# A change to a kernel

A Trainium2 kernel in raw Bass. Each change is traced through the code before it is run; then its result is given, and at the end why.

## The inputs

From the reference program:

~~~python
kernel_name = 'mk_decoder_preln_d1_seqx_r8_863f4c'
~~~

The reference program's inputs, by name, type and shape:

~~~text
x: float32 [64, 64, 128]
ctx_1024: float32 [64, 64, 128]
L0_attn_W_in: float32 [256, 128]
L0_attn_b_in: float32 [256]
L0_attn_W_s: float32 [128, 128]
L0_attn_b_s: float32 [128]
L0_attn_W_o: float32 [128, 128]
L0_attn_b_o: float32 [128]
L0_ffn_router_w: float32 [7, 128]
L0_ffn_routing_bias: float32 [7]
L0_ffn_sw1: float32 [352, 128]
L0_ffn_sw2: float32 [128, 352]
L0_ffn_sw3: float32 [352, 128]
L0_ffn_ew1: float32 [7, 352, 128]
L0_ffn_ew2: float32 [7, 128, 352]
L0_ffn_ew3: float32 [7, 352, 128]
~~~

## The kernel

This version passes the check below. Parts that the changes do not touch are left out, as marked.

~~~python
from contextlib import ExitStack
import numpy as np
import concourse.bass as bass
from concourse import mybir
F32 = mybir.dt.float32
F32R = mybir.dt.float32r
BF16 = mybir.dt.bfloat16
I32 = mybir.dt.int32
U32 = mybir.dt.uint32
ALU = mybir.AluOpType
ACT = mybir.ActivationFunctionType
AX_X = mybir.AxisListType.X
P = 128
NSEQ, T, D = 64, 64, 128
TOK = NSEQ * T
NT = TOK // P
CT = 4
NC = NT // CT
CW = CT * P
NE = 7
SH = NE
HID = 352
KC = 3
KW = [128, 128, HID - 256]
NS = (TOK - NE) // P + NE
# ... lines 26 to 29 left out
CAP = TOK + P
TABLE = NE * CAP + (NS - NT) * P
EPS = 1e-5
BIG = 1e30
class Track:
    def __init__(self, sem):
        self.sem, self.n = sem, 0
    def __call__(self, ins, by=1):
        self.n += by
        ins.then_inc(self.sem, by)
        return (self.sem, self.n)
def after(eng, *marks):
    for m in marks:
        if m is not None:
            eng.wait_ge(m[0], m[1])
def program(nc, x, ctx, ctxT, w_gT, w_v, b_in, w_sT, b_s, w_oT, b_o, router, r_bias, w13, w2, out):
    pe, dve, act, pool, sp = nc.tensor, nc.vector, nc.scalar, nc.gpsimd, nc.sync
    stack = ExitStack()
    with stack:
        def sem(name):
            return stack.enter_context(nc.semaphore(name))
        def sb(name, shape, dt=F32, at=stack, side=None):
            return at.enter_context(nc.sbuf_tensor(name, shape, dt, side=side))
        pe_done, dve_done, act_done, pool_done = (Track(sem(n)) for n in ("pe_done", "dve_done", "act_done", "pool_done"))
        bank = [stack.enter_context(nc.psum_tensor(f"bank{i}", [P, 512], F32)) for i in range(8)]
        def load(eng, dst, src, name):
            s = sem(name)
            eng.dma_start(dst, src).then_inc(s, 16)
# ... lines 58 to 60 left out
        dist = nc.dram_tensor("dist", [NSEQ, T, T], F32, kind="Internal").ap()
        routed = nc.dram_tensor("routed", [TABLE, ROW], F32, kind="Internal").ap()
        xr = sb("xr", [P, NT, D])
# ... lines 64 to 66 left out
        minus_r = sb("minus_r", [P, P], F32R)
        w2_sb = sb("w2_sb", [P, NE + 1, KC, D])
        rt = sb("rt", [P, NE + 1])
        ident = sb("ident", [P, P])
        iota_i = sb("iota_i", [P, P], I32)
        iota_f = sb("iota_f", [P, P])
# ... lines 73 to 81 left out
        x_in = [load(sp, xr[:, c * CT:(c + 1) * CT, :], rows(x)[:, c * CT:(c + 1) * CT, :], f"x_in{c}") for c in range(1)]
        cn = sb("cn", [P, NT, D])
        bounds = sb("bounds", [P, 2, NT])
        def fetch_table(func):
            act_done(act.activation(scratch[:, :], ident[0:1, 0:1], func))
            after(act, (act_done.sem, act_done.n))
# ... lines 88 to 90 left out
        m_ident = pool_done(pool.affine_select(out=ident[:, :], in_=ident[:, :], compare_op=ALU.not_equal, fill=1.0,
                                               base=0, pattern=[[-1, P]], channel_multiplier=1))
# ... lines 93 to 117 left out
        Q = NSEQ
# ... lines 119 to 121 left out
        dd = sb("dd", [P, HT2, T], at=early, side="right")
# ... lines 123 to 125 left out
        W = sb("W", [P, HT2 + 1])
        swap = sb("swap", [P, P])
        both = sb("both", [P, Q], BF16)
        crossing = sb("crossing", [P, T])
        mirror = sb("mirror", [P, 4])
        pool_done(pool.memset(R[:, 0, :], BIG))
        pool_done(pool.memset(R[:, 1:, 0:1], BIG))
        pool_done(pool.memset(W[:, 0:1], 1.0))
        after(pool, m_iota)
# ... lines 135 to 141 stand in the diff
            for t in range(CT):
# ... lines 143 to 157 stand in the diff
            w_g = sb("w_g", [P, D], at=st)
            w_val = sb("w_val", [P, D], at=st)
            w_s = sb("w_s", [P, D], at=st)
            w_sv = sb("w_sv", [P, D], at=st)
            w_o = sb("w_o", [P, D], at=st)
            bias = sb("bias", [P, 6], at=st)
            bo = sb("bo", [P, D], at=st)
            bo_hi = sb("bo_hi", [P, D], F32R, at=st)
            bo_lo = sb("bo_lo", [P, D], at=st)
            bo_2 = sb("bo_2", [P, D], F32R, at=st)
            one = sb("one", [P, P], at=st)
            one_r = sb("one_r", [P, P], F32R, at=st)
# ... lines 170 to 175 left out
            halves = sb("halves", [P, 2, P], F32R, at=st)
            normT = sb("normT", [P, 2, P], F32R, at=st)
            xn = sb("xn", [P, 2, CT, D], at=st)
            xnT = sb("xnT", [P, 2, CW], at=st)
            keep = sb("keep", [P, 2, CW], at=st)
            sv = sb("sv", [P, 2, CW], at=st)
            gv = sb("gv", [P, 2, CW], at=st)
            h = sb("h", [P, 2, CW], at=st)
            sn = sb("sn", [P, 2, CT, D], at=st)
            sT = sb("sT", [P, 2, CW], at=st)
            d2 = sb("d2", [P, 2, CT, T], at=early, side="right")
            m_w = [load(act, w_g[:, :], w_gT, "l_wg"), load(act, w_val[:, :], w_v, "l_wv"), load(act, w_s[:, :], w_sT, "l_ws"),
                   load(act, bias[:, 0:2], b_in, "l_bin"), load(act, bias[:, 2:3], b_s, "l_bs"), load(act, w_o[:, :], w_oT, "l_wo")]
            m_bo = load(act, bo[:, :], b_o.rearrange("(a d) -> a d", a=1).broadcast_to([P, D]), "l_bo")
            cn_in, cT_in = {}, {}
            for c in range(1, NC + 4):
                if c < NC:
                    x_in.append(load(sp, xr[:, c * CT:(c + 1) * CT, :], rows(x)[:, c * CT:(c + 1) * CT, :], f"x_in{c}"))
                if 0 <= c - 3 < NC:
                    k = c - 3
                    cn_in[k] = load(sp, cn[:, k * CT:(k + 1) * CT, :], rows(ctx)[:, k * CT:(k + 1) * CT, :], f"cn_in{k}")
                if 0 <= c - 4 < NC:
                    k = c - 4
                    cT_in[k] = load(sp, cT[:, k * CW:(k + 1) * CW], ctxT[:, k * CW:(k + 1) * CW], f"cT_in{k}")
            m_rt = load(sp, rt[:, :], router, "rt_in")
            m_w13 = {e: load(sp, w13_sb[:, e, :] if e < NE else w13_sh[:, :], w13[:, e, :], f"w13_in{e}") for e in range(NE, -1, -1)}
            m_w2 = {e: load(sp, w2_sb[:, e, :, :], w2[:, e, :, :], f"w2_in{e}") for e in range(NE, -1, -1)}
            m = pool_done(pool.memset(one[:, :], 1.0))
            after(pool, m)
            m_one = pool_done(pool.affine_select(out=one[:, :], in_=one[:, :], compare_op=ALU.is_ge, fill=0.0,
                                                 base=1, pattern=[[0, P]], channel_multiplier=-1))
            m_sel = pool_done(pool.memset(pick[:, :, :, :], 0.0))
# ... lines 208 to 231 stand in the diff
            dist_rows = dist.rearrange("k i j -> (k i) j").rearrange("(n p) j -> p n j", p=P)
            SC = NSEQ // NC
            def fetch_distances(c):
                sp.wait_ge(s_dist[c % 2], (c // 2 + 1) * 16)
                for u in range(2):
                    sp.dma_start(near[u * Q + c * SC:u * Q + (c + 1) * SC, :, :],
                                 dist[c * SC:(c + 1) * SC, u * HT2:(u + 1) * HT2, :]).then_inc(s_near, 16)
            def old(name, c):
                return hist.get((name, c))
            def mark(name, c, m):
                hist[(name, c)] = m
                return m
            def need(name, c):
                assert c < 0 or (name, c) in hist, (name, c)
                return hist.get((name, c))
# ... lines 247 to 262 stand in the diff
                after(pool, m_xn)
                mark("xadd", c, pool_done(pool.tensor_tensor(xr[:, s, :], xr[:, s, :], xn[:, b, :, :], ALU.add)))
                after(act, m_t, need("SVp", c - 2))
                mark("xnT", c, act_done(act.copy(xnT[:, b, :], X_T[:, :])))
            def gates_of(c):
                b = c % 2
                after(pe, need("xnT", c), m_w[0], need("keep", c - 1))
                mark("Zp", c, pe_done(pe.matmul(Z[:, :], w_g[:, :], xnT[:, b, :], start=True, stop=True)))
                after(pe, m_fold, need("tanh", c - 1))
# ... lines 272 to 278 stand in the diff
            def squares(c):
                b = c % 2
                after(act, cn_in[c], need("sq", c - 2))
# ... lines 282 to 316 stand in the diff
                    after(pool, m)
                    mark("shift1", c, pool_done(pool.tensor_scalar(shift1[:, b, :], shift1[:, b, :], -1.0, None, ALU.mult)))
                m = pool_done(pool.tensor_tensor(norms[:, c, 0, :], rstds[:, 1, s], rstds[:, 1, s], ALU.mult))
                after(pool, m)
                m = pool_done(pool.tensor_scalar(norms[:, c, 0, :], norms[:, c, 0, :], -D * EPS, float(D), ALU.mult, ALU.add))
                parts = halves[:, b, 0:64].rearrange("p (a k) -> p a k", a=2)
                after(pool, m, need("sq", c), m_halves, need("normt", c - 2))
                m = pool_done(pool.tensor_copy(parts[:, :, 0:CT], norms[:, c, :, :]))
                after(pool, m)
# ... lines 326 to 332 stand in the diff
                if own < CT:
                    after(act, need("shift1", c), need("sTt", c - 2))
                    for t in range(own, CT):
                        n = c * CT + t
                        mark("sn", c, act_done(act.activation(sn[:, b, t, :], xr[:, n, :], ACT.Identity, bias=shift1[:, b, t:t + 1], scale=rstds[:, 1, n:n + 1])))
            def state_turned(c):
                b = c % 2
                after(pe, need("sn_dve", c), need("sn", c) if c < NC - 2 else None, need("sT", c - 1))
# ... lines 341 to 347 stand in the diff
                after(act, m_nt)
# ... lines 349 to 356 stand in the diff
                    pe_done(pe.matmul(o[:, a], cT[:, c * CW + t * P:c * CW + (t + 1) * P], sT[:, b, a], start=True, stop=False, skip_group_check=True))
                    pe_done(pe.matmul(o[:, a], pick_r[:, 0, t, :], normT[:, b, :], start=False, stop=False, skip_group_check=True))
                    mark(("ABt", t), c, pe_done(pe.matmul(o[:, a], normT[:, b, :], pick_r[:, 1, t, :], start=False, stop=True, skip_group_check=True)))
                mark("ABp", c, need(("ABt", CT - 1), c))
            def evict(c):
                b = c % 2
                after(act, need("ABp", c))
                if c >= 2:
                    act.wait_ge(s_dist[b], c // 2 * 16)
# ... lines 366 to 423 stand in the diff
                m_sel = pool_done(pool.affine_select(out=side, in_=side, compare_op=ALU.not_equal, fill=1.0,
# ... lines 425 to 477 stand in the diff
            state_turned(c + 1)
            product(c)
            evict(c)
            product(c + 1)
            evict_last()
            m_dist = [(s_near, ((NC - 1) * 2 + SC) * 16)]
            stage1_end = [(t.sem, t.n) for t in (pe_done, dve_done, act_done, pool_done)]
        m1 = pool_done(pool.iota(prio_i[:, :], [[-1, NE]], base=NE, channel_multiplier=0))
        m2 = pool_done(pool.iota(i128_i[:, :], [[P, NT]], base=0, channel_multiplier=0))
        after(pool, m1)
        pool_done(pool.tensor_copy(prio[:, :], prio_i[:, :]))
        after(pool, m2)
# ... lines 490 to 494 left out
        m1 = pool_done(pool.memset(tri[:, :], 1.0))
        m2 = pool_done(pool.memset(restart[:, :, :], 1.0))
# ... lines 497 to 501 left out
        pool_done(pool.affine_select(out=tri[:, :], in_=tri[:, :], compare_op=ALU.is_gt, fill=0.0,
                                     base=0, pattern=[[1, P]], channel_multiplier=-1))
# ... lines 504 to 530 left out
            after(pool, m)
            m = pool_done(pool.memset(mirror[a * HT2:(a + 1) * HT2, 3:4], (2 * T if a == 3 else T) - 0.5))
        m_mirror = m
        after(pool, m_mirror)
# ... lines 535 to 540 stand in the diff
            nl = sb("nl", [P, HT2, T], BF16, at=st)
            yu = sb("yu", [P, HT2, T], BF16, at=st)
            gate2 = sb("gate2", [P, HT2, T + 1], BF16, at=st)
# ... lines 544 to 563 left out
            ahead = [a[0:Q, :, :].rearrange("q i j -> q (i j)") for a in (dd, near)]
            back = [a[Q:P, :, :].rearrange("q i j -> q (i j)") for a in (dd, near)]
            for r in blocks:
                a = slice(r.start * T, r.stop * T)
                act_done(act.activation(ahead[0][:, a], ahead[1][:, a], ACT.Sqrt))
                m_dd.append(act_done(act.activation(back[0][:, a], back[1][:, ::-1][:, a], ACT.Sqrt)))
            after(sp, m_tri, m_dd[-1])
            m_rb = load(sp, rb[:, :], r_bias.rearrange("(a e) -> a e", a=1).broadcast_to([P, NE]), "l_rb")
            spare = routed[NE * CAP:, :].rearrange("(k p) r -> p k r", p=P)
            m_spare = load(sp, spare, fill[:, None, :].to_broadcast([P, NS - NT, ROW]), "spare_out")
            row_dd = [next((m_dd[k] for k, r in enumerate(blocks) if r.start == i), None) for i in range(HT2)]
            def keep_busy(count):
                for _ in range(count):
                    pe_done(pe.matmul(bank[5][:, :], warm[:, 0:P], warm[:, :], start=True, stop=True))
# ... lines 578 to 601 stand in the diff
                m_gate[k] = act_done(act.mul(gate2[:, r, 1:], nl[:, r, :], 2.0 * T))
            def stops(k):
                r = ROWS[k]
                n = r.stop - r.start
                after(dve, m_up[r.stop - 1])
                m_stop[k] = dve_done(dve.tensor_tensor(stop[:, r, 1:], yu[:, r, :], even[:, None, :].to_broadcast([P, n, T]), ALU.add))
# ... lines 608 to 658 left out
            m_total = dve_done(dve.tensor_tensor(total[:, :], last[:, 1:], meet[:, :], ALU.add))
# ... lines 660 to 663 left out
            m_slot = dve_done(dve.scalar_tensor_tensor(slot[:, :], total[:, :], least[:, :], crossing[:, :], ALU.is_le, ALU.mult))
# ... lines 665 to 667 left out
            m = dve_done(dve.tensor_scalar(W[:, HT2:HT2 + 1], best[:, :], mirror[:, 0:1], mirror[:, 1:2], ALU.mult, ALU.add))
            after(dve, m_dF[len(ROWS) - 1])
            for i in range(HT2 - 1, 0, -1):
# ... lines 671 to 676 stand in the diff
            after(dve, m, m_wd)
            for k in range(2):
                dve_done(dve.tensor_copy(Wd[0:Q, k, :, 0:HT2], W[0:Q, None, k:k + HT2].to_broadcast([Q, 2, HT2])))
            for k in range(2):
                turned = W[Q:P, ::-1][:, k:k + HT2]
                m = dve_done(dve.tensor_copy(Wd[Q:P, k, :, HT2:T], turned[:, None, :].to_broadcast([Q, 2, HT2])))
            after(pe, m)
            for k in range(2):
                m = pe_done(pe.matmul(WT[:, k * Q:(k + 1) * Q], Wd[:, k, :, :].rearrange("q a i -> q (a i)"), both[:, :], start=True, stop=True))
# ... lines 686 to 692 left out
            stage2_end = [m_paths] + [(t.sem, t.n) for t in (dve_done, act_done, pool_done)]
# ... lines 694 to 710 left out
        ekc, skc = (room.take(NS, NE, parts=1) for _ in range(2))
        ekf, ekr, started_at = (room.take(NS, parts=1) for _ in range(3))
# ... lines 713 to 716 left out
        middle = sb("middle", [P, NT])
        reach = sb("reach", [P, NT])
        shift = sb("shift", [P, NT])
# ... lines 720 to 725 stand in the diff
        fetch_table(ACT.Silu)
        for e in (pe, dve, act, pool, sp):
            after(e, *stage2_end)
        m_id = pool_done(pool.iota(pay[:, :, ROW - 1:].bitcast(I32), [[P, NT], [1, 1]], base=0, channel_multiplier=1))
        ALIGN, X_T, RING, Y, ROUTE = bank[0], bank[2], (bank[3], bank[4], bank[5], bank[1]), bank[6], bank[7]
# ... lines 731 to 733 left out
        m = dve_done(dve.tensor_tensor(middle[:, :], bounds[:, 0, :], bounds[:, 1, :], ALU.add))
        m2 = dve_done(dve.tensor_tensor(reach[:, :], bounds[:, 1, :], bounds[:, 0, :], ALU.subtract))
        after(dve, m)
        m_mid = dve_done(dve.tensor_scalar(middle[:, :], middle[:, :], -0.5, None, ALU.mult))
# ... lines 738 to 740 left out
        def distance_to_middle(c):
            after(act, m_mid, m_iota, old("al", c - 2))
            for t in range(CT):
                mark(("abs", t), c, act_done(act.activation(mk[:, c % 2, t, :], iota_f[:, :], ACT.Abs,
                                                            bias=middle[:, c * CT + t:c * CT + t + 1])))
# ... lines 746 to 768 left out
        def normed(c):
            if c < OWN:
                dve.wait_ge(*old("rstd", c))
# ... lines 772 to 780 left out
        def turned(c):
# ... lines 782 to 785 left out
        def keep_turned(c):
            act.wait_ge(*old("turned", c))
# ... lines 788 to 905 left out
        def store_x3(c):
            after(sp, old("x3", c))
            sp.dma_start(rows(out)[:, c * CT:(c + 1) * CT, :], xr[:, c * CT:(c + 1) * CT, :]).then_inc(s_x3, 16)
        def shared():
            last, m_y = None, None
            for c in range(NC):
# ... lines 912 to 923 left out
                m_mid = multiply(c, 1, *last)
                if c >= 2:
                    finish_x3(c - 1, m_y)
# ... lines 927 to 934 stand in the diff
        def turn_x(s):
            pe.wait_ge(s_xi[s % XB], (s // XB + 1) * 16)
            pe.transpose(X[s % 2], xs[:, s % XB, 0:D], ident[:, :]).then_inc(s_x, 1)
        def high_x(s):
            act.wait_ge(s_x, s + 1)
            act.copy(xs_hi[:, s % 2, :], X[s % 2]).then_inc(s_xh, 1)
        def low_x(s):
            dve.wait_ge(s_xh, s + 1)
            dve.tensor_tensor(xs_lo[:, s % 2, :], X[s % 2], xs_hi[:, s % 2, :].bitcast(F32), ALU.subtract).then_inc(s_xT, 1)
        def finish_shared(m_mid, m_h):
            c, o = NC - 1, (Y, X_T, ALIGN, RING[1])
            after(pe, m_mid, m_w2[SH], old("x3", c - 1), old("xT", c), old("x2", c), free[("ring", 1)])
            for t in range(CT):
                r = slice(t * P, (t + 1) * P)
                for k in range(KC - 1):
                    pe.matmul(o[t][:, 0:D], h[0:KW[k], c % 2, k, r], w2_sb[0:KW[k], SH, k, :], start=(k == 0), stop=False, skip_group_check=True)
            after(pe, old("assigned", 0)[1])
            turn_x(0)
            high_x(0)
            low_x(0)
            after(pe, m_h)
            k, order = KC - 1, (3, 2, 0, 1)
            for t in order:
                r = slice(t * P, (t + 1) * P)
# ... lines 959 to 1066 left out
            next(assign, None)
        for _ in expert:
            pass
        m_end, m_rows, m_ek = old("assigned", 0)
# ... lines 1071 to 1077 stand in the diff
            for c in range(4):
                store_x3(c)
            after(sp, m_end)
            sp.load(fill_reg, fill_at[0:1, 0:NE])
            for e in range(NE):
                base = sp.snap(fill_reg[e], min_val=e * CAP, max_val=e * CAP + TOK)
                sp.dma_start(routed[bass.ds(base, P), :], fill[:, :]).then_inc(s_end[e], 16)
            for c in range(4, NC - 2):
                store_x3(c)
            sp.wait_ge(s_put, NT * 16)
            after(sp, m_rows, m_spare, *((s_end[e], 16) for e in range(NE)))
            for s in range(NS):
# ... lines 1090 to 1093 left out
                if s >= XB:
                    sp.wait_ge(s_o[(s - XB) % 4], ((s - XB) // 4 + 1) * 16)
                base = sp.snap(row_reg[s % 4], min_val=0, max_val=TABLE - P)
                sp.dma_start(xs[:, s % XB, :], routed[bass.ds(base, P), :]).then_inc(s_xi[s % XB], 16)
        def pe_tiles():
            up_reg = [pe.alloc_register(f"up_expert{k}") for k in range(4)]
            down_reg = [pe.alloc_register(f"down_expert{k}") for k in range(4)]
            pe.load(up_reg, up_at[0:1, 0:4])
            for s in range(NS + 2):
                i, j, k = s % 2, (s + 1) % 2, s % 4
                if s < NS:
                    base = pe.snap(up_reg[k], min_val=0, max_val=(NE - 1) * 2 * HID)
                    pe.wait_ge(s_xT, s + 1)
                    if s >= 2:
                        pe.wait_ge(s_h, s - 1)
                    left = xs_hi[:, i, :], xs_lo[:, i, :]
                    if s == 1:
                        pe.wait_ge(*old("x3", NC - 1))
                    three(A[i][:, 0:HID], left, (hi_flat[:, bass.ds(base, HID)], lo_flat[:, bass.ds(base, HID)])).then_inc(s_a, 1)
                    if s == 0:
                        pe.wait_ge(*old(("x3", 3), NC - 1))
                    three(U[i][:, 0:HID], left, (hi_flat[:, bass.ds(base + HID, HID)], lo_flat[:, bass.ds(base + HID, HID)])).then_inc(s_u, 1)
                if k == 0:
# ... lines 1117 to 1142 stand in the diff
                if s < NS:
                    act.wait_ge(s_a, s + 1)
# ... lines 1145 to 1177 stand in the diff
                pool.wait_ge(s_ys, s + 1)
                pool.indirect_dma_start(out_rows, bass.IndirectOffsetOnAxis(ap=xs[:, s % XB, ROW - 1:ROW].bitcast(U32), axis=0),
                                        y[:, s % 4, :], None, bounds_check=TOK - 1, oob_is_err=False,
# ... lines 1181 to 1186 stand in the diff
        dve_tiles()
        pool_tiles()
        after(sp, *((s_o[k], 16 * len(range(k, NS, 4))) for k in range(4)))
_OUTS = [((64, 64, 128), "float32")]
def kernel(**inputs):
# ... lines 1192 to 1213 left out
    for name, a in args_np.items():
        a = _np.ascontiguousarray(a)
        arrays[f"in_{name}"] = a
        args.append(nc.dram_tensor(f"in_{name}", a.shape, _mybir.dt.from_np(a.dtype), kind="ExternalInput").ap())
    args.append(nc.dram_tensor("out_0", (64, 64, 128), _mybir.dt.float32, kind="ExternalOutput").ap())
# ... lines 1219 to 1221 left out
~~~

## The check

Each version is built for the chip and then run in the instruction-level simulator with its race detector on. The run must end, and the outputs must be finite and agree with the reference within bounds. A version can fail by a data race, a semaphore race, a deadlock, NaN or inf, wrong values, a read of memory that it has not written, or a refusal by the build. The simulator fills memory that was never written with NaN and refuses most reads of bytes that still belong to an earlier tile.

## Change 1, to the kernel above

~~~diff
--- before.py
+++ after.py
@@ -135,7 +135,7 @@
         pool_done(pool.tensor_scalar(even[:, :], iota_f[:, 0:T], 2.0, None, ALU.mult))
         m_early = pool_done(pool.tensor_scalar(odd[:, :], iota_f[:, 0:T], 2.0, 1.0, ALU.mult, ALU.add))
         bn_read = []
-        def moments(k, c, src_ready):
+        def ln_stats(k, c, src_ready):
             g = len(bn_read) % BNR
             after(dve, src_ready, bn_read[-BNR] if len(bn_read) >= BNR else None)
             marks = [dve_done(dve.bn_stats(bn[:, g, t, :], xr[:, c * CT + t, :])) for t in range(CT)]
@@ -143,15 +143,11 @@
                 after(dve, marks[t])
                 m = dve_done(dve.bn_aggr(mvs[:, k, c * CT + t, :], bn[:, g, t, :]))
             bn_read.append(m)
-            return m
-        def rstd_of(k, c, m):
             s = slice(c * CT, (c + 1) * CT)
             after(dve, m)
             m = dve_done(dve.tensor_scalar(ve[:, k, s], mvs[:, k, s, 1], EPS, None, ALU.add))
             after(pool, m, m_half)
             return pool_done(pool.tensor_tensor(rstds[:, k, s], ve[:, k, s], half[:, s], ALU.pow))
-        def ln_stats(k, c, src_ready):
-            return rstd_of(k, c, moments(k, c, src_ready))
         def normalise(k, n, dst):
             return dve_done(dve.tensor_scalar(dst, xr[:, n, :], mvs[:, k, n, 0:1], rstds[:, k, n:n + 1], ALU.subtract, ALU.mult))
         with ExitStack() as st:
@@ -208,24 +204,21 @@
             X_T, Z, SV, OUT, S_T, NORM, AB = bank[0:7]
             after(act, m_ident)
             fetch_table(ACT.Sigmoid)
+            after(act, m_w[3], m_w[4])
+            act_done(act.mul(bias[:, 3:4], bias[:, 0:1], -1.0))
+            m_nb = act_done(act.mul(bias[:, 4:5], bias[:, 2:3], -1.0))
             def keep_warm(count):
                 for _ in range(count):
                     pe_done(pe.matmul(bank[7][:, :], warm[:, 0:P], warm[:, :], start=True, stop=True))
             after(pe, m_warm)
-            keep_warm(14)
+            keep_warm(8)
             after(pe, m_w[1], m_w[2])
-            m_wsv = pe_done(pe.matmul(OUT[:, 0:D], w_val[:, :], w_s[:, :], start=True, stop=True))
+            pe_done(pe.matmul(OUT[:, 0:D], w_val[:, :], w_s[:, :], start=True, stop=True))
             after(pe, m_w[3])
-            m_bin = pe_done(pe.matmul(NORM[:, 0:1], w_s[:, :], bias[:, 1:2], start=True, stop=True))
-            keep_warm(2)
-            after(act, m_wsv)
-            m_fold = act_done(act.copy(w_sv[:, :], OUT[:, 0:D]))
-            def fold_biases():
-                after(act, m_w[3], m_w[4])
-                act_done(act.mul(bias[:, 3:4], bias[:, 0:1], -1.0))
-                m_nb = act_done(act.mul(bias[:, 4:5], bias[:, 2:3], -1.0))
-                after(act, m_bin, m_nb)
-                return act_done(act.activation(bias[:, 5:6], NORM[:, 0:1], ACT.Identity, bias=bias[:, 4:5], scale=-1.0))
+            m = pe_done(pe.matmul(NORM[:, 0:1], w_s[:, :], bias[:, 1:2], start=True, stop=True))
+            after(act, m, m_nb)
+            act_done(act.copy(w_sv[:, :], OUT[:, 0:D]))
+            m_fold = act_done(act.activation(bias[:, 5:6], NORM[:, 0:1], ACT.Identity, bias=bias[:, 4:5], scale=-1.0))
             hist = {}
             s_dist = [sem("dist_even"), sem("dist_odd")]
             s_near = sem("near_in")
@@ -247,16 +240,12 @@
             def span(c):
                 return slice(c * CT, (c + 1) * CT)
             def stats_in(c):
-                mark("mom0", c, moments(0, c, x_in[c]))
-            def variance_in(c):
-                mark("rstd", c, rstd_of(0, c, need("mom0", c)))
-            def normed_in(c, ahead=None):
+                mark("rstd", c, ln_stats(0, c, x_in[c]))
+            def normed_in(c):
                 b, s = c % 2, span(c)
                 after(dve, need("rstd", c), need("xnT", c - 2), need("xadd", c - 2))
                 for t in range(CT):
                     m_xn = normalise(0, c * CT + t, xn[:, b, t, :])
-                    if t == 0 and ahead is not None:
-                        variance_in(ahead)
                 after(pe, m_xn, m_ident, need("xnT", c - 1))
                 for t in range(CT):
                     m_t = pe_done(pe.transpose(X_T[:, t * P:(t + 1) * P], xn[:, b, t, :], ident[:, :]))
@@ -272,7 +261,7 @@
                 mark("SVp", c, pe_done(pe.matmul(SV[:, :], w_sv[:, :], xnT[:, b, :], start=True, stop=True)))
             def squash(c):
                 b = c % 2
-                after(act, need("Zp", c), need("scan", c - 2), m_bias)
+                after(act, need("Zp", c), need("scan", c - 2))
                 mark("keep", c, act_done(act.activation(keep[:, b, :], Z[:, :], ACT.Sigmoid, bias=bias[:, 3:4], scale=-1.0)))
                 after(act, need("SVp", c))
                 mark("tanh", c, act_done(act.activation(sv[:, b, :], SV[:, :], ACT.Tanh, bias=bias[:, 5:6], scale=-1.0)))
@@ -282,35 +271,27 @@
                 for t in range(CT):
                     m = act_done(act.activation(sq[:, b, t, :], cn[:, c * CT + t, :], ACT.Square, accum_out=norms[:, c, 1, t:t + 1]))
                 mark("sq", c, m)
-            def values(c):
+            def scan_states(c):
                 b = c % 2
                 after(dve, need("keep", c), need("tanh", c))
-                mark("gv", c, dve_done(dve.scalar_tensor_tensor(gv[:, b, :], keep[:, b, :], 1.0, sv[:, b, :], ALU.subtract, ALU.mult)))
-            def scan_states(c):
-                b = c % 2
-                after(dve, need("gv", c))
+                m = dve_done(dve.scalar_tensor_tensor(gv[:, b, :], keep[:, b, :], 1.0, sv[:, b, :], ALU.subtract, ALU.mult))
+                after(dve, m)
                 m = dve_done(dve.memset(keep[:, b, 0:CW:T], 0.0))
                 after(dve, m, need("OUTp", c - 2))
                 mark("scan", c, dve_done(dve.tensor_tensor_scan(h[:, b, :], keep[:, b, :], gv[:, b, :], 0.0, ALU.mult, ALU.add)))
             def project(c):
                 b = c % 2
-                o = OUT if c < NC - 1 else SV
-                after(pe, m_bo2, need("x1", c - 1) if c < NC - 1 else need("tanh", c))
-                pe_done(pe.matmul(o[:, :], one_r[:, :], bo_2[:, None, :].to_broadcast([P, CT, D]), start=True, stop=False, skip_group_check=True))
+                after(pe, m_bo2, need("x1", c - 1))
+                pe_done(pe.matmul(OUT[:, :], one_r[:, :], bo_2[:, None, :].to_broadcast([P, CT, D]), start=True, stop=False, skip_group_check=True))
                 after(pe, need("scan", c), m_w[5])
                 for t in range(CT):
-                    m = pe_done(pe.matmul(o[:, t * D:(t + 1) * D], h[:, b, t * P:(t + 1) * P], w_o[:, :], start=False, stop=True, skip_group_check=True))
+                    m = pe_done(pe.matmul(OUT[:, t * D:(t + 1) * D], h[:, b, t * P:(t + 1) * P], w_o[:, :], start=False, stop=True, skip_group_check=True))
                 mark("OUTp", c, m)
             def joined(c):
-                s = span(c)
-                o = OUT if c < NC - 1 else SV
+                b, s = c % 2, span(c)
                 after(dve, need("OUTp", c), need("xadd", c))
-                mark("x1", c, dve_done(dve.tensor_tensor(xr[:, s, :], o[:, :].rearrange("p (t d) -> p t d", d=D), xr[:, s, :], ALU.add)))
-            def state_stats(c):
-                mark("mom1", c, moments(1, c, need("x1", c)))
-            def state_rows(c):
-                b, s = c % 2, span(c)
-                m_r2 = mark("rstd1", c, rstd_of(1, c, need("mom1", c)))
+                m_x1 = mark("x1", c, dve_done(dve.tensor_tensor(xr[:, s, :], OUT[:, :].rearrange("p (t d) -> p t d", d=D), xr[:, s, :], ALU.add)))
+                m_r2 = mark("rstd1", c, ln_stats(1, c, m_x1))
                 after(pool, m_r2, need("sn", c - 2))
                 if c < NC - 2:
                     m = pool_done(pool.tensor_tensor(shift1[:, b, :], mvs[:, 1, s, 0], rstds[:, 1, s], ALU.mult))
@@ -326,7 +307,7 @@
                 mark("halves", c, pool_done(pool.tensor_tensor(parts[:, :, CT:2 * CT], norms[:, c, :, :], parts[:, :, 0:CT].bitcast(F32), ALU.subtract)))
             def state_normed(c):
                 b = c % 2
-                own = 1 if c < NC - 2 else CT
+                own = 2 if c < NC - 2 else CT
                 after(dve, need("rstd1", c), need("sTt", c - 2))
                 for t in range(own):
                     mark("sn_dve", c, normalise(1, c * CT + t, sn[:, b, t, :]))
@@ -341,7 +322,7 @@
                 for t in range(CT):
                     m = pe_done(pe.transpose(S_T[:, t * P:(t + 1) * P], sn[:, b, t, :], ident[:, :]))
                 m_t = mark("sTt", c, m)
-                after(pe, need("halves", c), need("normT", c - 1), m_bias)
+                after(pe, need("halves", c), need("normT", c - 1), m_fold)
                 m_nt = mark("normt", c, pe_done(pe.transpose(NORM[:, 0:P], halves[:, b, :].bitcast(F32), ident[:, :])))
                 after(act, m_t, need("ABp", c - 2))
                 mark("sT", c, act_done(act.mul(sT[:, b, :], S_T[:, :], -2.0)))
@@ -349,8 +330,7 @@
                 mark("normT", c, act_done(act.copy(normT[:, b, :], NORM[:, 0:P])))
             def product(c):
                 b = c % 2
-                after(pe, need("sT", c), need("normT", c), m_pick, cT_in[c])
-                after(pe, *((need("d2", c - 1),) if c < NC - 1 else (need("xnT", c), need("keep", c))))
+                after(pe, need("sT", c), need("normT", c), m_pick, cT_in[c], need("d2", c - 1))
                 for t in range(CT):
                     a = slice(t * P, (t + 1) * P)
                     o = AB if c < NC - 1 else (X_T, Z)[t // 2]
@@ -366,58 +346,41 @@
                 for q in range(2):
                     r = slice(q * T, (q + 1) * T)
                     m = mark("d2", c, act_done(act.activation(d2[r, b, :, :], AB[r, :].rearrange("p (t j) -> p t j", t=CT)[:, :, r], ACT.Relu)))
+                after(sp, m)
+                sp.dma_start(dist_rows[:, c * CT:(c + 1) * CT, :], d2[:, b, :, :]).then_inc(s_dist[b], 16)
                 if c:
                     fetch_distances(c - 1)
-                after(sp, m)
-                sp.dma_start(dist_rows[:, c * CT:(c + 1) * CT, :], d2[:, b, :, :]).then_inc(s_dist[b], 16)
             def evict_last():
                 c, b = NC - 1, (NC - 1) % 2
-                for eng in (act, dve):
-                    eng.wait_ge(s_dist[b], c // 2 * 16)
+                act.wait_ge(s_dist[b], c // 2 * 16)
                 for part in range(2):
-                    eng, o = (act, dve)[part], (X_T, Z)[part]
                     two = slice(2 * part, 2 * part + 2)
-                    after(eng, need(("ABt", 2 * part + 1), c))
-                    done = []
+                    after(act, need(("ABt", 2 * part + 1), c))
+                    o = (X_T, Z)[part]
                     for q in range(2):
                         r = slice(q * T, (q + 1) * T)
-                        left = o[r, :].rearrange("p (t j) -> p t j", t=CT)[:, two, r]
-                        if part:
-                            done.append(dve_done(dve.tensor_scalar(d2[r, b, two, :], left, 0.0, None, ALU.max)))
-                        else:
-                            done.append(act_done(act.activation(d2[r, b, two, :], left, ACT.Relu)))
-                    for q in range(2):
-                        r = slice(q * T, (q + 1) * T)
+                        m = act_done(act.activation(d2[r, b, two, :], o[r, :].rearrange("p (t j) -> p t j", t=CT)[:, two, r], ACT.Relu))
                         queue = act if q else sp
-                        after(queue, done[q])
+                        if q == 0 and part:
+                            fetch_distances(c - 1)
+                        after(queue, m)
                         for t in range(2 * part, 2 * part + 2):
                             k = 2 * (c * CT + t) + q
                             queue.dma_start(near[k:P:Q, :, :], d2[r, b, t, :]).then_inc(s_near, 16)
-                fetch_distances(c - 1)
             stats_in(0)
-            variance_in(0)
             stats_in(1)
-            normed_in(0, 1)
-            keep_warm(2)
-            m_bias = fold_biases()
+            normed_in(0)
+            gates_of(0)
+            squash(0)
+            stats_in(2)
+            normed_in(1)
             after(act, m_one, m_bo)
             act_done(act.copy(one_r[:, :], one[:, :]))
             m_bohi = act_done(act.copy(bo_hi[:, :], bo[:, :]))
-            gates_of(0)
-            squash(0)
-            stats_in(2)
-            normed_in(1, 2)
-            squares(0)
             gates_of(1)
             squash(1)
-            after(dve, m_bohi, m_ident)
-            m = dve_done(dve.tensor_tensor(bo_lo[:, :], bo[:, :], bo_hi[:, :].bitcast(F32), ALU.subtract))
-            after(dve, m)
-            m = dve_done(dve.tensor_scalar(bo_lo[:, :], bo_lo[:, :], ident[:, 1:2], None, ALU.mult))
-            after(dve, m)
-            m_bo2 = dve_done(dve.scalar_tensor_tensor(bo_2[:, :], bo_hi[:, :].bitcast(F32), ident[:, 0:1], bo_lo[:, :], ALU.mult, ALU.add))
             stats_in(3)
-            normed_in(2, 3)
+            normed_in(2)
             for base in (0, 4, 32, 36):
                 side = pick[:, base // 32, :, :]
                 after(pool, m_sel)
@@ -425,53 +388,53 @@
                                                  base=-base, pattern=[[-1, CT], [0, P]], channel_multiplier=1))
             m_pick = m_sel
             m_halves = pool_done(pool.memset(halves[:, :, :].bitcast(F32), 0.0))
+            after(dve, m_bohi, m_ident)
+            m = dve_done(dve.tensor_tensor(bo_lo[:, :], bo[:, :], bo_hi[:, :].bitcast(F32), ALU.subtract))
+            after(dve, m)
+            m = dve_done(dve.tensor_scalar(bo_lo[:, :], bo_lo[:, :], ident[:, 1:2], None, ALU.mult))
+            after(dve, m)
+            m_bo2 = dve_done(dve.scalar_tensor_tensor(bo_2[:, :], bo_hi[:, :].bitcast(F32), ident[:, 0:1], bo_lo[:, :], ALU.mult, ALU.add))
+            squares(0)
             squares(1)
             for c in range(NC - 2):
-                values(c)
-                if c:
-                    state_rows(c - 1)
+                if c < NC - 3:
+                    gates_of(c + 2)
+                if c >= 2:
+                    evict(c - 2)
                 scan_states(c)
                 project(c)
-                gates_of(c + 2)
+                if c == NC - 3:
+                    gates_of(c + 2)
                 squares(c + 2)
-                if c >= 2:
-                    evict(c - 2)
-                if c + 4 < NC:
-                    stats_in(c + 4)
                 if c:
                     state_normed(c - 1)
                 squash(c + 2)
                 if c == 0:
                     after(act, m_pick)
                     m_pick = act_done(act.copy(pick_r[:, :, :, :], pick[:, :, :, :]))
-                else:
+                if c:
                     state_turned(c - 1)
+                if c + 4 < NC:
+                    stats_in(c + 4)
                 if c + 3 < NC:
-                    normed_in(c + 3, c + 4 if c + 4 < NC else None)
+                    normed_in(c + 3)
                 if c:
                     product(c - 1)
                 joined(c)
-                state_stats(c)
             c = NC - 2
-            values(c)
-            state_rows(c - 1)
+            evict(c - 2)
             scan_states(c)
             project(c)
-            evict(c - 2)
             state_normed(c - 1)
             state_turned(c - 1)
-            values(c + 1)
+            keep_warm(4)
+            scan_states(c + 1)
             joined(c)
-            scan_states(c + 1)
             project(c + 1)
             product(c - 1)
             keep_warm(5)
-            state_stats(c)
-            state_rows(c)
+            evict(c - 1)
             joined(c + 1)
-            evict(c - 1)
-            state_stats(c + 1)
-            state_rows(c + 1)
             state_normed(c)
             state_turned(c)
             state_normed(c + 1)
@@ -535,6 +498,8 @@
         loan = sb("loan", [P, NT, D])
         w13_hi = sb("w13_hi", [P, NE, 2 * HID], F32R)
         w13_lo = sb("w13_lo", [P, NE, 2 * HID], F32R)
+        w2_hi = sb("w2_hi", [P, NE, KC, D], F32R)
+        w2_lo = sb("w2_lo", [P, NE, KC, D], F32R)
         with ExitStack() as st:
             ROWS = [slice(0, 16), slice(16, 28), slice(28, 32)]
             mn = sb("mn", [P, 2, T], at=st)
@@ -578,24 +543,28 @@
             m_nl, m_up, m_gate, m_stop, m_dF = ({} for _ in range(5))
             hi_flat, lo_flat = (w[:, :, :].rearrange("p e h -> p (e h)") for w in (w13_hi, w13_lo))
             raw_flat = w13_sb[:, :, :].rearrange("p e h -> p (e h)")
+            raw2_flat, hi2_flat, lo2_flat = (w[:, 0:NE, :, :].rearrange("p e k d -> p (e k d)") for w in (w2_sb, w2_hi, w2_lo))
             LOW = bank[2:5] + bank[6:8]
             splits = -(-NE * 2 * HID // CW)
             weights = {}
-            def block(k):
-                return slice(k * CW, min((k + 1) * CW, NE * 2 * HID))
+            def pieces(flats, wide, loads):
+                cuts = [slice(a, min(a + CW, NE * wide)) for a in range(0, NE * wide, CW)]
+                return [tuple(f[:, a] for f in flats) + (loads[a.start // wide], loads[(a.stop - 1) // wide]) for a in cuts]
+            PIECES = pieces((raw_flat, hi_flat, lo_flat), 2 * HID, m_w13) + pieces((raw2_flat, hi2_flat, lo2_flat), KC * D, m_w2)
+            def rest_bank(k):
+                return LOW[k % len(LOW)][:, 0:PIECES[k][0].shape[1]]
             def high_part(k):
-                a = block(k)
-                after(act, m_w13[a.start // (2 * HID)], m_w13[(a.stop - 1) // (2 * HID)])
-                weights["hi", k] = act_done(act.copy(hi_flat[:, a], raw_flat[:, a]))
-                o = LOW[k % len(LOW)][:, 0:a.stop - a.start]
-                after(pe, m_w13[a.start // (2 * HID)], m_w13[(a.stop - 1) // (2 * HID)], weights.get(("lo", k - len(LOW))))
-                pe_done(pe.matmul(o, ident[:, :], raw_flat[:, a], start=True, stop=False))
+                raw, hi, lo, m1, m2 = PIECES[k]
+                after(act, m1, m2)
+                weights["hi", k] = act_done(act.copy(hi, raw))
+                o = rest_bank(k)
+                after(pe, m1, m2, weights.get(("lo", k - len(LOW))))
+                pe_done(pe.matmul(o, ident[:, :], raw, start=True, stop=False))
                 pe.wait_ge(*weights["hi", k])
-                weights["rest", k] = pe_done(pe.matmul(o, minus_r[:, :], hi_flat[:, a], start=False, stop=True))
+                weights["rest", k] = pe_done(pe.matmul(o, minus_r[:, :], hi, start=False, stop=True))
             def low_part(k):
-                a = block(k)
                 act.wait_ge(*weights["rest", k])
-                weights["lo", k] = act_done(act.copy(lo_flat[:, a], LOW[k % len(LOW)][:, 0:a.stop - a.start]))
+                weights["lo", k] = act_done(act.copy(PIECES[k][2], rest_bank(k)))
             def gates(k):
                 r = ROWS[k]
                 after(act, m_nl[r.stop - 1], m_pads)
@@ -671,6 +640,12 @@
                 after(dve, m)
                 m = dve_done(dve.scalar_tensor_tensor(junk[:, :], odd[:, :], W[:, i + 1:i + 2], dF[:, i, :], ALU.is_le, ALU.mult,
                                                       accum_out=W[:, i:i + 1]))
+                if i % 2 == 0 and 18 <= i <= 30:
+                    k = splits + (30 - i) // 2
+                    if k < len(PIECES):
+                        high_part(k)
+                    if k > splits:
+                        low_part(k - 1)
                 if i == 16:
                     after(pe, m)
                     keep_busy(16)
@@ -720,6 +695,8 @@
         XB = 12
         xs = sb("xs", [P, XB, ROW])
         h = sb("h_ffn", [P, 2, KC, CW])
+        hT_hi = sb("hT_hi", [P, 2, KC, P], F32R)
+        hT_lo = sb("hT_lo", [P, 2, KC, P], F32R)
         xs_hi = sb("xs_hi", [P, 2, P], F32R)
         xs_lo = sb("xs_lo", [P, 2, P], F32R)
         s_put, s_x3 = sem("s_put"), sem("x3_out")
@@ -927,8 +904,8 @@
                 last = m_up
                 yield
             finish_shared(m_mid, multiply(NC - 1, KC - 1, *last))
-        s_x, s_xh, s_xT, s_a, s_u, s_g, s_h, s_t, s_hT, s_y, s_ys = (sem("tile_" + n) for n in
-            ("x", "x_hi", "x_lo", "a", "u", "silu", "h", "turned", "hT", "y", "y_out"))
+        s_x, s_xh, s_xT, s_a, s_u, s_g, s_h, s_t, s_hh, s_hT, s_y, s_ys = (sem("tile_" + n) for n in
+            ("x", "x_hi", "x_lo", "a", "u", "silu", "h", "turned", "h_hi", "h_lo", "y", "y_out"))
         s_xi = [sem(f"tile_in{k}") for k in range(XB)]
         s_o = [sem(f"tile_put{k}") for k in range(4)]
         X = [bank[7][:, CW - P:], bank[1][:, CW - P:]]
@@ -1071,7 +1048,7 @@
         A, U, Y, HT = (bank[3], bank[0]), (bank[4], bank[5]), (bank[7], bank[1]), (bank[6], bank[2])
         s_end = [sem(f"end_fill{e}") for e in range(NE)]
         out_rows = out.rearrange("b t d -> (b t) d")
-        w2_flat = w2_sb[:, :, :, :].rearrange("p e k d -> p (e k d)")
+        hi2_flat, lo2_flat = (w[:, :, :, :].rearrange("p e k d -> p (e k d)") for w in (w2_hi, w2_lo))
         def sp_tiles():
             row_reg = [sp.alloc_register(f"tile_row{k}") for k in range(4)]
             fill_reg = [sp.alloc_register(f"fill_row{k}") for k in range(NE)]
@@ -1117,26 +1094,29 @@
                     pe.load(down_reg, down_at[0:1, s:s + 4])
                 if k == 3:
                     pe.load(up_reg, up_at[0:1, s + 1:s + 5])
-                if s >= 4:
-                    pe.wait_ge(s_ys, s - 3)
                 if s + 2 < NS:
+                    if s >= 4:
+                        pe.wait_ge(s_ys, s - 3)
                     if s < 2:
                         pe.wait_ge(s_xT, s + 1)
                     turn_x(s + 2)
-                if s >= 2:
-                    base = pe.snap(down_reg[k], min_val=0, max_val=(NE - 1) * KC * D)
-                    pe.wait_ge(s_hT, s - 1)
-                    for q in range(KC):
-                        m = pe.matmul(Y[i][:, 0:D], h[0:KW[q], i, q, 0:P], w2_flat[0:KW[q], bass.ds(base + q * D, D)],
-                                      start=(q == 0), stop=(q == KC - 1), skip_group_check=True)
-                    m.then_inc(s_y, 1)
                 if 1 <= s <= NS:
                     if s >= 3:
                         pe.wait_ge(s_hT, s - 2)
                     pe.wait_ge(s_h, s)
                     for q in range(KC):
-                        m = pe.transpose(HT[j][0:KW[q], q * P:(q + 1) * P], g[:, j, q * P:q * P + KW[q]], ident[:, :])
+                        m = pe.transpose(HT[j][:, q * P:(q + 1) * P], g[:, j, q * P:(q + 1) * P], ident[:, :])
                     m.then_inc(s_t, 1)
+                if s >= 2:
+                    base = pe.snap(down_reg[k], min_val=0, max_val=(NE - 1) * KC * D)
+                    pe.wait_ge(s_hT, s - 1)
+                    if s >= 4:
+                        pe.wait_ge(s_ys, s - 3)
+                    for q, (left, right) in enumerate(((hT_hi, hi2_flat), (hT_hi, lo2_flat), (hT_lo, hi2_flat))):
+                        for k2 in range(KC):
+                            m = pe.matmul(Y[i][:, 0:D], left[:, i, k2, :], right[:, bass.ds(base + k2 * D, D)],
+                                          start=(q == 0 and k2 == 0), stop=(q == 2 and k2 == KC - 1), skip_group_check=True)
+                    m.then_inc(s_y, 1)
         def act_tiles():
             for s in range(NS + 1):
                 i, j = s % 2, (s + 1) % 2
@@ -1145,33 +1125,35 @@
                     if s >= 2:
                         act.wait_ge(s_t, s - 1)
                     act.activation(g[:, i, 0:HID], A[i][:, 0:HID], ACT.Silu).then_inc(s_g, 1)
+                if s >= 1:
+                    act.wait_ge(s_t, s)
+                    if s >= 3:
+                        act.wait_ge(s_y, s - 2)
+                    act.copy(hT_hi[:, j, :, :].rearrange("p k t -> p (k t)"), HT[j][:, 0:KC * P]).then_inc(s_hh, 1)
                 if s + 2 < NS:
                     act.wait_ge(s_u, s + 1)
                     if s >= 2:
                         act.wait_ge(s_y, s - 1)
                     high_x(s + 2)
-                if s >= 1:
-                    act.wait_ge(s_t, s)
-                    if s >= 3:
-                        act.wait_ge(s_y, s - 2)
-                    act.copy(h[:, j, 0:2, 0:P], HT[j][:, 0:2 * P].rearrange("p (k t) -> p k t", k=2))
-                    act.copy(h[0:KW[2], j, 2, 0:P], HT[j][0:KW[2], 2 * P:3 * P]).then_inc(s_hT, 1)
         def dve_tiles():
             for s in range(NS + 2):
-                i, k = s % 2, (s - 2) % 4
+                i, j, k = s % 2, (s + 1) % 2, (s - 2) % 4
                 if s < NS:
                     dve.wait_ge(s_u, s + 1)
                     dve.wait_ge(s_g, s + 1)
                     dve.tensor_tensor(g[:, i, 0:HID], U[i][:, 0:HID], g[:, i, 0:HID], ALU.mult).then_inc(s_h, 1)
-                if s >= 2:
-                    dve.wait_ge(s_y, s - 1)
-                if s + 2 < NS:
-                    low_x(s + 2)
+                if 1 <= s <= NS:
+                    dve.wait_ge(s_hh, s)
+                    dve.tensor_tensor(hT_lo[:, j, :, :].rearrange("p k t -> p (k t)"), HT[j][:, 0:KC * P],
+                                      hT_hi[:, j, :, :].rearrange("p k t -> p (k t)").bitcast(F32), ALU.subtract).then_inc(s_hT, 1)
                 if s >= 2:
                     n = s - 2
+                    dve.wait_ge(s_y, s - 1)
                     if n >= 4:
                         dve.wait_ge(s_o[k], n // 4 * 16)
                     dve.tensor_scalar(y[:, k, :], Y[i][:, 0:D], xs[:, n % XB, D:D + 1], None, ALU.mult).then_inc(s_ys, 1)
+                if s + 2 < NS:
+                    low_x(s + 2)
         def pool_tiles():
             pool.wait_ge(s_x3, NC * 16)
             for s in range(NS):
@@ -1181,6 +1163,8 @@
                                           compute_op=ALU.add).then_inc(s_o[s % 4], 16)
         after(pe, m_ek, *m_w2.values(), *(free[("ring", i)] for i in range(NR)), free[("h", 0)], free[("h", 1)])
         after(act, free[("h", 0)], free[("h", 1)], free[("g", 0)], free[("g", 1)])
+        m_zero = act_done(act.mul(g[:, :, HID:KC * P], iota_f[:, 0:2 * (KC * P - HID)].rearrange("p (a b) -> p a b", a=2), 0.0))
+        after(pe, m_zero)
         sp_tiles()
         pe_tiles()
         act_tiles()
~~~

### Trace

1. Hunks in order.
   - `moments`/`rstd_of` merge into `ln_stats`.
   - The bias folding moves ahead of `stats_in(0)` (NORM, `bias`), and `m_bias` disappears.
   - `normed_in` loses `ahead`, and `values` goes back into `scan_states`.
   - `project`/`joined` use only OUT.
   - `own` becomes 2, and `product` loses waits.
   - `evict` issues its store before its fetch, and `evict_last` is wholly on ACT.
   - The stage 1 order is rearranged.
   - `w2_hi/lo` are allocated, and pieces 10.. are split inside the dF loop over LOW banks 2, 3, 4, 6, 7.
   - `hT_hi/lo` and `s_hh` are new.
   - PE, ACT and DVE tile loops are reordered over banks 0-7.
   - `m_zero` writes `g[:, :, 352:384]`.

2. Bias folding. Does `squash(0)` read `bias[:, 3:4]` before the ACT `mul` is complete? `squash` waits for `Zp`. The PE matmul for it waited for `xnT`, a later count of `act_done`. That count cannot be reached without the earlier `mul`. `bias[:, 5:6]` is covered by `after(pe, m_fold, ...)` before `SVp`. `m_fold` itself waits for `m`, the second PE product, and for `m_nb`. The first product is an earlier increment of the same PE semaphore, so the read of OUT is ordered.

3. OUT and NORM reuse. `project(0)` writes OUT after `m_bo2`. That DVE chain waits for `m_bohi`, an ACT count above `m_fold`. `state_turned` waits for `m_fold` before NORM. For c=7, `project` waits for `x1` of 6, and `joined(c)` stands before `project(c + 1)`.

4. Stage 1 names and order.
   - At c=0, `gates_of(2)` finds `xnT` of 2, and `normed_in(3)` finds `rstd` of 3.
   - At c=2, `evict(0)` follows `product(0)` from c=1, and `product(1)` then finds `d2` of 0.
   - At c=5, `gates_of(7)` comes after `project(5)`; `keep` of 6 came from c=4.
   - In the tail, `evict(4)`, `product(5)`, `evict(5)`, `product(6)`, `evict(6)`, `product(7)` satisfy each `need("d2", c - 1)`.
   - `product(7)` overwrites X_T and Z with no explicit `xnT`/`keep` wait. `need("sT", 7)` is a later ACT count than both.

5. Distances. `evict_last` waits `s_dist[1] >= 48`, the stores of c=1, 3, 5. It fetches c=6 once, at part 1, q=0. Earlier fetches are 0..5. Increments on `s_near` are 14 from fetches plus 8 direct, matching `((NC - 1) * 2 + SC) * 16` = 352. Store before fetch in `evict` only changes sequencing on SP; `fetch_distances` still waits for the previous tile's full count.

6. Row normalisation. `own=2` leaves t=2, 3 to ACT, which waits for `shift1` and `sTt` of c-2. PE waits for both `sn_dve` and `sn` when c<6. For 6 and 7 DVE makes all four.

7. Weight pieces. `splits` = ceil(4928/512) = 10. The second group is 2688/512, so 6 pieces; `PIECES` has 16. Even i from 30 to 18 gives k=10..16. `high_part` runs for 10..15, `low_part` for 10..15 (the last at k=16). Every piece is completed. Piece 10 uses LOW[0] after `("lo", 5)`; piece 15 uses LOW[0] after `("lo", 10)`. The calls for pieces 0..9 and the bank of WT lie in omitted lines. Load keys: 2688-1 over 384 is 6, so all keys exist. Stage 3 waits for the final ACT count in `stage2_end`, covering every `lo` copy.

8. Uninitialised rows. Chunk 2 of w2 has 96 real rows, but the new split and products read all 128. The load `w2_sb[:, e, :, :]` covers all partitions. For `g`, columns 352..383 are now transposed. `m_zero` writes them: the output is [P, 2, 32] and the source `iota_f[:, 0:64]` has the same shape. `after(pe, m_zero)` puts that before the first transpose, and ACT waits for both `free[("g", ...)]`. The SiLU and DVE product touch only 0:352. The width of `g` is in an omitted line. HT is written fully, 384 columns by 128 partitions, before the full-width copies.

9. Tile loop, `hT`. At PE s, tile s-1 goes to HT[j] after `s_hT >= s - 2`, meaning tile s-3 has been read by ACT and then DVE. ACT overwrites `hT_hi[j]` after `s_y >= s - 2`, the product of tile s-3. DVE's `hT_lo` follows through `s_hh`. At s=2, product 0 waits `s_hT >= 1`, given by DVE s=1. At the last s=NS+1, it waits `s_hT >= NS`, given by DVE s=NS.

10. Is there a cycle? PE s needs `s_h >= s` from DVE s-1. That DVE trip's predecessors end with `ys` of tile s-4 and `low_x(s)`, needing `s_y >= s - 3` and high_x(s) of ACT s-2. ACT s needs `s_t >= s` before `high_x(s + 2)`, and PE issues those transposes before the Y product. DVE s then waits `s_hh >= s` and `s_y >= s - 1`, both available without a later DVE instruction. The order advances.

11. Banks 7 and 1 hold both X[i] and Y[i]. `turn_x(s + 2)` writes after `s_ys >= s - 3` and, through the A product, after `s_xT >= s + 1`. The Y product of s-2 comes later on PE; `high_x(s + 2)` waits `s_y >= s - 1`, so ACT never reads during it. With s+2>=NS the wait on `s_ys` is repeated before Y.

12. ACT against DVE there. DVE now reads Y[i] after `s_y >= s - 1`, and ACT's `high_x(s + 2)` reads X[i] in the same bank after the same value. Formerly `low_x` preceded the Y read and waited for `s_xh`. Does anything else separate them? For s=4 nothing does: both reads may run together. The Trainium skill's PSUM page counts two readers of one bank and quadrant as a collision on silicon. The columns are disjoint (0:128 and 384:512) and neither access writes, so no value depends on the order. Whether the simulator's detector reports read against read is not shown. This is the one open exposure.

13. Space. `w2_hi/lo` add 21,504 bytes per partition and `hT_hi/lo` add 6,144. A total cannot be formed, since `room`, `g` and others are omitted. The visible stage 3 buffers come to about 153 KB against roughly 208 KiB.

14. Weighing: no lost write, stale read or cycle was found. The riskiest new access is the DVE read of Y beside ACT's read of X; PE writes to that bank are closed by `act.wait_ge(s_y, s - 1)` and the `s_ys` waits, but the two reads remain unordered. Added space is second. The forecast is a pass, with a bank conflict as the chief alternative.

Verdict before the run: it passes the check (chance of passing: 70 in 100).

### Result

The version failed with a data race.

~~~text
PsumBankConflict: PSUM bank conflict (core 0): Activation READ(bank7) and the earlier DVE READ(bank7) both use PSUM bank 7, partitions 0-31, and nothing orders them: the earlier instruction is DVE instruction #696 and engine Activation is only synchronized with DVE instructions through #692.
Prior Instruction I-6874 : DVE TensorScalarPtr wait:S[tile_y]>=1 out=[dt.float32@loan_set+1024:[[4096, 128], [1, 128]]] in=[dt.float32@bank7_set:[[512, 128], [1, 128]], dt.float32@xs_set+128:[[1560, 128], [1, 1]]] op0=AluOpType.mult reverse0=False op1=AluOpType.bypass reverse1=False apply_transpose=False is_tensor_scalar_addr=False is_scalar_tensor_tensor=False is_tensor_tensor_scan=False negate_second_output=False  update:S[tile_y_out]++1
Current Instruction I-6510 : ACT TensorCopy wait:S[tile_x]>=5 out=[dt.float32r@xs_hi_set:[[256, 128], [1, 128]]] in=[dt.float32@bank7_set+384:[[512, 128], [1, 128]]]  update:S[tile_x_hi]++1
~~~

## Trying a fix

Step 12 found it: DVE #696, the `Y[0]` read after `tile_y>=1`, and ACT's `high_x(4)` (`tile_x>=5`) share bank 7. ACT needs that read's `tile_y_out` increment. Waiting on `s_ys` in `act_tiles` supplies it, for bank 1 too, and keeps the new DVE order.

~~~diff
--- before.py
+++ after.py
@@ -1134,5 +1134,5 @@
                     act.wait_ge(s_u, s + 1)
                     if s >= 2:
-                        act.wait_ge(s_y, s - 1)
+                        act.wait_ge(s_ys, s - 1)
                     high_x(s + 2)
         def dve_tiles():
~~~

DVE trip s raises `s_ys` to s - 1 on finishing its Y read, so `high_x(s + 2)` follows it in either bank. That read needs `s_g`, `s_hh` and PE's product, all available before this ACT wait, and `low_x(s + 2)` stands after it: no cycle appears. The new wait implies the old `s_y` count. No space is added. The remaining risk is a later fault in the tile loop or wrong values, hidden by the early stop. Chance of passing: 85 in 100.

The patched version passed the check.

The run confirms that `act.wait_ge(s_ys, s - 1)` closes the pair and that the loop ends with agreeing values; the version was not run on a chip. The patch cures the fault. The forecast's list of needs is short: from `n >= 4` the read also stands behind `dve.wait_ge(s_o[k], n // 4 * 16)`, so `high_x` now does too. That overlap is given up. That wait leans on Pool's puts, which start only after `pool.wait_ge(s_x3, NC * 16)`. The stores of the last two chunks are not among the printed lines, so for that path only the run shows that no cycle arises. By the printed waits, putting `low_x` back before the read would also order the pair; that was not run.

## Why change 1 failed

The deciding rule is on the Trainium skill's PSUM page: two engines on one bank and quadrant collide, reads included. If they overlap on a chip, it raises `PSUM_COLLISION` and mostly returns wrong data (not run). Before the change, `dve.wait_ge(s_xh, s + 1)` inside `low_x` held the later `Y` read back until ACT's copy was done.

The trace in hindsight. Step 12 reached the pair and then discounted it. It wrote "neither access writes, so no value depends on the order" and "Whether the simulator's detector reports read against read is not shown".

The conclusion of the first sentence is false on a chip by the very page it cited. That page says ScalarE-read with VectorE-read raises the error even at disjoint columns, and that colliding readers mostly get wrong data. The second left open whether the gap would be reported. The result shows that the check's detector reports two engines' unordered reads of one PSUM bank on the same partitions as a data race.

In the message, `tile_y>=1` and `tile_x>=5` place the reported pair at s=2; the step's s=4 is a later instance of the same gap.

Step 14 called the two reads unordered and still forecast a pass at 70. A pair that no wait orders should have decided it.

Recounted, these figures hold: 352 on `s_near`, 16 pieces, 21,504 and 6,144 bytes.

To carry over. When a change moves a consumer past another instruction on its queue, list the waits that the old order gave it. If the two accesses share a PSUM bank and a 32-partition quadrant, two reads by ACT and DVE still need an order, whatever their columns.
